# A change to a kernel

A Trainium2 kernel in raw Bass. Each change is traced through the code before it is run; then its result is given, and at the end why.

## The inputs

From the reference program:

~~~python
kernel_name = 'mk_gnn_preln_d2_gnn_r8_f8fe67'
~~~

The reference program's inputs, by name, type and shape:

~~~text
x: float32 [6250, 256]
src: int32 [100000]
dst: int32 [100000]
edge_type_2: int32 [100000]
L0_gnn_mask_embed: float32 [256]
L0_gnn_Wl: float32 [3, 256, 256]
L0_gnn_Wr: float32 [3, 256, 256]
L0_gnn_b: float32 [3, 256]
L0_gnn_gamma: float32 [3, 256]
L0_gnn_beta: float32 [3, 256]
L0_gnn_rmean: float32 [3, 256]
L0_gnn_rvar: float32 [3, 256]
L1_gnn_W_rel: float32 [2, 256, 256]
L1_gnn_b_rel: float32 [2, 256]
L1_gnn_W_ih: float32 [1024, 256]
L1_gnn_b_ih: float32 [1024]
L1_gnn_b_hh: float32 [1024]
L1_gnn_W1: float32 [128, 256]
L1_gnn_b1: float32 [128]
L1_gnn_W2: float32 [128, 128]
L1_gnn_b2: float32 [128]
L1_gnn_W3: float32 [256, 128]
L1_gnn_b3: float32 [256]
~~~

## The kernel

This version passes the check below. Parts that the changes do not touch are left out, as marked.

~~~python
from contextlib import ExitStack
from math import ceil, floor, sqrt
import concourse.bass as bass
from concourse import mybir
F32 = mybir.dt.float32
I32 = mybir.dt.int32
U8 = mybir.dt.uint8
ALU = mybir.AluOpType
ACT = mybir.ActivationFunctionType
AX = mybir.AxisListType
N, E, D = 6250, 100000, 256
P = 128
KD = D // P
TN = 125
TILES = N // TN
LAYERS = 3
EPS = 1e-5
W = D + 2
CHUNKS = -(-E // P)
BLOCKS = -(-CHUNKS // P)
CP = BLOCKS * P
FULL = E // (P * P)
LASTC = CHUNKS - 1 - FULL * P
LASTE = E - (CHUNKS - 1) * P
FAR = 16384.0
J = 18
SMAX = CHUNKS - J
R = 64
RPAD = 66
JP = 20
GRP = 2
XB = 5
STEPS = TILES // XB
PA = 112
FG = 16
FGROUPS = -(-CHUNKS // FG)
FROW0 = RPAD - FG
PER_TILE = E / P / TILES
SPREAD, SLACK = 0.05, 2.0
ROWS_EVERY, ROWS_FROM = 44, 70
ROW_CHUNKS = [*range(ROWS_FROM, CHUNKS, ROWS_EVERY), CHUNKS - 1]
NRC = len(ROW_CHUNKS)
OWN_ROWS = {1: (8, 24), 2: (12, 8, 12), 3: (12, 4, 8)}
OWN_SLOTS = {1: 4, 2: 2, 3: 2}
OWN_SEMS = 4
LOAD = 16
def own_last(L, m):
    return ((m + 1) * P - 1) // sum(OWN_ROWS[L])
def own_begin(L, m):
    return m * P // sum(OWN_ROWS[L])
def own_chunks(L):
    every = ceil(P / sum(OWN_ROWS[L]) * PER_TILE)
    for c0 in range(every, CHUNKS):
        cs = list(range(c0, CHUNKS - J - 12, every))
        if all(s_high(own_last(L, m) + 2) + J <= c and c not in ROW_CHUNKS for m, c in enumerate(cs)):
            break
    u = OWN_SLOTS[L]
    assert all(last_reader(cs[m - u]) <= own_begin(L, m) for m in range(u, len(cs)))
    return every, cs
ROW_SEMS = 8
LU = 4
assert TN * TILES == N and FGROUPS * FG <= CP and FROW0 * W >= TILES * W and LASTE < P
def s_low(t):
    return min(SMAX, max(0, ceil(PER_TILE * t - 0.5 - sqrt(SPREAD * t * (TILES - t) + SLACK) - 1e-3)))
def s_high(t):
    return min(SMAX, floor(PER_TILE * t - 0.5 + sqrt(SPREAD * t * (TILES - t) + SLACK) + 1e-3))
HEADS, LATES = 2, 2
HEAD = s_low(HEADS)
STORED = TILES - LATES
FROM = STORED * TN
LG = 3
LGROUPS = [range(c, min(c + LG, HEAD)) for c in range(0, HEAD, LG)]
LT0, LSTEP = 14, 2
NFIRST = 8
LAST_UNITS = TILES - 5
RELS = 8192.0
def late_group(t):
    return (t - LT0) // LSTEP if t >= LT0 and (t - LT0) % LSTEP == 0 and (t - LT0) // LSTEP < len(LGROUPS) else -1
def heads_of(c):
    return [t for t in range(HEADS) if s_low(t) <= c <= s_high(t) + J - 1]
TAIL0 = CHUNKS // GRP * GRP - (GRP if CHUNKS % GRP == 0 else 0)
GROUPS_OF = [list(range(c, c + GRP)) for c in range(0, TAIL0, GRP)]
GROUPS_OF += [list(range(c, min(c + 2, CHUNKS))) for c in range(TAIL0, CHUNKS, 2)]
MAIN = TAIL0 // GRP
NROWS = R // GRP + len(GROUPS_OF) - MAIN
GROUP_OF = {c: g for g, cs in enumerate(GROUPS_OF) for c in cs}
def shift(L):
    return R // 2 * (L % 2)
def rows_sem(L, c):
    g = GROUP_OF[c]
    return (g + shift(L) // GRP) % (R // GRP) if g < MAIN else R // GRP + g - MAIN
def gathered(L, cs):
    return 16 * len([c for c in cs if c not in by_rows(L)])
def rows_count(L, c):
    mine = rows_sem(L, c)
    return sum(gathered(i, cs) for i in range(L + 1) for g, cs in enumerate(GROUPS_OF)
               if rows_sem(i, cs[0]) == mine and (i, g) <= (L, GROUP_OF[c]))
def row_slot(m):
    return R + m % (RPAD - R)
def slot(L, c):
    return row_slot(ROW_CHUNKS.index(c)) if c in ROW_CHUNKS else (c + shift(L)) % R
def rows_in(m):
    return LASTE if ROW_CHUNKS[m] == CHUNKS - 1 else P
def own_count(L, m):
    return sum(16 * P for i in OWN_CHUNKS for r in range(len(OWN_CHUNKS[i]))
               if r % OWN_SEMS == m % OWN_SEMS and (i, r) <= (L, m))
def row_count(L, m):
    return sum(16 * rows_in(r) for i in range(L + 1) for r in range(NRC)
               if r % ROW_SEMS == m % ROW_SEMS and (i, r) <= (L, m))
UNITS = []
for c0 in range(0, CHUNKS, LU):
    UNITS.append((c0, [c for c in range(c0, min(c0 + LU, CHUNKS)) if c not in ROW_CHUNKS]))
    UNITS += [(c, [c]) for c in range(c0, min(c0 + LU, CHUNKS)) if c in ROW_CHUNKS]
def units_to(c):
    return max(u + 1 for u, (_, cs) in enumerate(UNITS) if min(cs) <= c)
def units_of(t):
    first, last = (units_to(min(s_high(i) + J - 1, CHUNKS - 1)) if i >= 0 else 0 for i in (t - 1, t))
    return range(first, last)
def last_reader(c):
    return max(t for t in range(TILES) if s_low(t) <= c)
OWN_EVERY = {i: own_chunks(i)[0] for i in OWN_ROWS}
OWN_CHUNKS = {i: own_chunks(i)[1] for i in OWN_ROWS}
def by_rows(L):
    return ROW_CHUNKS + OWN_CHUNKS.get(L, [])
def freed_by(L, c):
    if c >= R:
        return L * TILES + last_reader(c - R) + 1
    held = max(i for i in range(CHUNKS) if (i + shift(L - 1)) % R == (c + shift(L)) % R)
    return (L - 1) * TILES + last_reader(held) + 1
def gnn(nc, x, src, dst, rel, mask_embed, Wl, Wr, b, gamma, beta, rmean, rvar,
        WrelT, b_rel, WihT, b_ih, b_hh, W1T, b1, W2T, b2, W3T, b3, out):
    ctx = ExitStack()
    with ctx:
        ctx.enter_context(nc.allow_non_contiguous_dma(reason="bias columns and row ends: a few elements"))
        def sb(name, shape, dt=F32):
            return ctx.enter_context(nc.sbuf_tensor(name, shape, dt))
        def sem(name):
            return ctx.enter_context(nc.semaphore(name))
        H = [nc.dram_tensor(f"h{i}_dram", (N, D), F32, kind="Internal").ap() for i in range(LAYERS)]
        MSG = nc.dram_tensor("msg_dram", (2 * N, D), F32, kind="Internal").ap()
        msg_nrd = MSG.rearrange("(n r) d -> n r d", r=2)
        ident = sb("ident", [P, P])
        ones = sb("ones", [P, P])
        bound = sb("bound", [P, TILES + 1])
        eps_col = sb("eps_col", [P, 1])
        trow = sb("trow", [1, TILES])
        wl = sb("wl", [P, LAYERS, KD, D])
        wr = sb("wr", [P, LAYERS, KD, D])
        zrow = sb("zrow", [1, LAYERS * D])
        wrel = sb("wrel", [P, 2, KD, D])
        brelc = sb("brelc", [P, 2, KD])
        brelr = sb("brelr", [1, 2, D])
        wih = sb("wih", [P, KD, 4 * D])
        bihc = sb("bihc", [P, 2, 8])
        w1 = sb("w1", [P, KD, P])
        w2 = sb("w2", [P, P])
        w3 = sb("w3", [P, D])
        b12 = sb("b12", [P, 2])
        b3r = sb("b3r", [1, D])
        idx0 = sb("idx0", [P, CP], I32)
        idx1 = sb("idx1", [P, CP], I32)
        dstf = sb("dstf", [P, CP])
        poff = sb("poff", [32 * LAYERS + 1, TILES * JP], I32)
        srow = sb("srow", [1, TILES], I32)
        flags = sb("flags", [1, 1], I32)
        both = sb("both", [P, RPAD * W + 3840])
        ring = both[:, 0:RPAD * W]
        Hs = sb("Hs", [P, TILES * D])
        onehot = sb("onehot", [P, 2, J, TN])
        rdeg = sb("rdeg", [P, TILES])
        aggn = sb("aggn", [P, 2, D])
        xt = sb("xt", [P, 2, D])
        tT = sb("tT", [P, 2, 4, TN])
        stat = sb("stat", [P, 2, 12])
        idx_st = sb("idx_st", [P, FG], I32)
        idx_first = sb("idx_first", [P, NFIRST], I32)
        ust = sb("ust", [P, 2, LU, 6])
        umv = sb("umv", [P, 2, LU, 2])
        usc = sb("usc", [P, 2, 2, LU])
        sidx = sb("sidx", [32 * 3 + len(OWN_CHUNKS[3]), 2, P], I32)
        sidx_sp = sidx[0:NRC, :, :]
        sidx_own = {i: sidx[32 * i:32 * i + len(OWN_CHUNKS[i]), :, :] for i in OWN_CHUNKS}
        lns = sb("lns", [TN, XB, 6])
        lnm = sb("lnm", [TN, XB, 3])
        scr = both[:, RPAD * W:RPAD * W + 3840]
        def cut(at, n):
            return scr[:, at:at + n]
        hn = cut(0, D)
        tTh = cut(256, 2 * TN).rearrange("p (k n) -> p k n", k=2)
        y1 = cut(506, 4 * TN).rearrange("p (k n) -> p k n", k=4)
        msg = cut(1006, 4 * D).rearrange("p (q r d) -> p q r d", q=2, r=2)
        gate = cut(0, 6 * TN).rearrange("p (k n) -> p k n", k=6)
        cc = cut(750, 2 * TN).rearrange("p (k n) -> p k n", k=2)
        ct = cut(1000, 2 * TN).rearrange("p (k n) -> p k n", k=2)
        hid = cut(1250, 2 * TN).rearrange("p (k n) -> p k n", k=2)
        z12 = cut(1500, 2 * TN).rearrange("p (k n) -> p k n", k=2)
        ot = cut(1750, 2 * D).rearrange("p (q d) -> p q d", q=2)
        late_dst = cut(0, LG * HEADS * TN).rearrange("p (c h n) -> p c h n", h=HEADS, n=TN)
        late_src = cut(LG * HEADS * TN, 4 * LG * TN).rearrange("p (i c n) -> p i c n", i=4, n=TN)
        edge_row = [cut(2262 + HEAD * k, HEAD).bitcast(I32) for k in range(2)]
        own_at = {i: [(0 if i == 1 else 2320) + D * u for u in range(OWN_SLOTS[i])] for i in OWN_SLOTS}
        src_rel, is_late = cut(2400, HEAD), cut(2440, HEAD)
        late_of = cut(2840, 4 * HEADS * TN).rearrange("p (i h n) -> p i h n", i=4, h=HEADS)
        assert LG * (HEADS + 4) * TN <= 2300 and HEAD <= 40 and LATES * 2 == 4 and LATES <= STORED
        bn = wih[:, :, :].rearrange("p k n -> p (k n)")[:, 0:2 * LAYERS * D].rearrange("p (k d) -> p k d", k=2)
        bnrow = scr[0:1, 0:2 * LAYERS * D].rearrange("p (k d) -> p k d", k=2)
        maskb = xt[0:TN, 1, :]
        hot_flat = onehot[:, :, :, :].rearrange("p q j n -> p (q j n)")
        def edge_block(k, dt=None):
            a = hot_flat[:, k * CP:(k + 1) * CP]
            if dt is not None:
                a = a.bitcast(dt)
            return a.rearrange("p (j e) -> p j e", e=P)
        ei_dst, ei_src, ei_rel = (edge_block(k, I32) for k in range(3))
        ef_dst, ef_src = edge_block(3), edge_block(4)
        e_late = (STEPS - 2) * XB * D
        junk = Hs[:, e_late:e_late + BLOCKS * (P - 1)].rearrange("p (j e) -> p j e", e=P - 1)
        ef_msg = Hs[:, e_late + XB * D:e_late + XB * D + CP].rearrange("p (j e) -> p j e", e=P)
        before = cut(2 * CP, TILES * BLOCKS).rearrange("p (t j) -> p t j", j=BLOCKS)
        until = cut(2 * CP + 350, TILES * BLOCKS).rearrange("p (t j) -> p t j", j=BLOCKS)
        bad = cut(2 * CP + 700, 1)
        row = [scr[0:1, 2 * CP + 710 + 50 * k:2 * CP + 760 + 50 * k] for k in range(6)]
        fl = scr[0:1, 2 * CP + 1010:2 * CP + 1020]
        jrow = scr[0:1, 2 * CP + 1020:2 * CP + 1020 + 450]
        slot_of = wrel[0:32 * LAYERS + 1, :, :, :].rearrange("p r k n -> p (r k n)")[:, 0:CHUNKS].bitcast(I32)
        assert 2 * CP + 1470 <= 3840 and TILES * BLOCKS == 350
        ht = hot_flat[:, J * TN:J * TN + D]
        acc = ring
        ps = [ctx.enter_context(nc.psum_tensor(f"ps{q}", [P, 512], F32)) for q in range(2)]
        pA = ctx.enter_context(nc.psum_tensor("pA", [P, 512], F32))
        pB = ctx.enter_context(nc.psum_tensor("pB", [P, 512], F32))
        pC = ctx.enter_context(nc.psum_tensor("pC", [P, 512], F32))
        pD = ctx.enter_context(nc.psum_tensor("pD", [P, 512], F32))
        pE = ctx.enter_context(nc.psum_tensor("pE", [P, 512], F32))
        pI = ctx.enter_context(nc.psum_tensor("pI", [P, 512], F32))
# ... lines 236 to 256 left out
        N_EARLY, N_LATE = 16 * len(early_w), 16 * len(late_w)
        N_CONST = 6
# ... lines 259 to 353 left out
        def ready(eng, s, n):
            if n > 0:
                eng.wait_ge(s, n)
        def held(eng, s, n):
            eng.wait_ge(s, n)
            if not isinstance(n, int):
                eng.sem_inc(g_held, 1)
        def flag_of(eng):
            eng.wait_ge(s_tab, 1)
            return eng.value_load(flags[0:1, 0:1], min_val=0, max_val=1)
        def hs(t):
            return Hs[0:TN, bass.ds(t * D, D)]
        def stored(t):
            return s_st[t % 2] if t < STORED else s_end
        def all_stored(eng, L):
            for q in range(2):
                eng.wait_ge(s_st[q], 32 * L * STORED // 2)
            eng.wait_ge(s_end, 32 * LATES * L)
        def buffer_stored(eng, L, t):
            if t < 2:
                eng.wait_ge(s_end, 32 * LATES * L)
            else:
                eng.wait_ge(s_st[t % 2], 32 * (L * STORED // 2 + t // 2))
        def store_rows(eng, to, frm, t, landed):
            eng.dma_start(to[bass.ds(t * TN, PA)], frm[0:PA]).then_inc(landed, 16)
            eng.dma_start(to[bass.ds(t * TN + PA, TN - PA)], frm[PA:TN]).then_inc(landed, 16)
        def pe_turn(pe, L, k, q, h):
            pe.wait_ge(s_aggn, k + 1)
            for m in range(4 if L < LAYERS else 2):
                frm = aggn[0:TN, q, (m % 2) * P:(m % 2 + 1) * P] if m < 2 else h[:, (m % 2) * P:(m % 2 + 1) * P]
                i = pe.transpose(pA[:, m * TN:(m + 1) * TN], frm, ident[0:TN, 0:TN])
            i.then_inc(s_tr, 1)
        def pe_z(pe, L, k, q):
            pe.wait_ge(s_trc, k + 1)
            for m in range(4):
                w = (wl if m < 2 else wr)[:, L, m % 2, :]
                pe.matmul(pB[0:TN, 0:D], tT[:, q, m, :], w, start=(m == 0), stop=False)
            pe.matmul(pB[0:TN, 0:D], ones[0:1, 0:TN], zrow[0:1, L * D:(L + 1) * D],
                      start=False, stop=True).then_inc(s_z, 1)
        def pe_turn_h(pe, t):
            pe.wait_ge(s_hn, t + 1)
            for m in range(2):
                i = pe.transpose(pE[:, m * TN:(m + 1) * TN], hn[0:TN, m * P:(m + 1) * P], ident[0:TN, 0:TN])
            i.then_inc(s_trh, 1)
        def pe_y1(pe, t):
            pe.wait_ge(s_trhc, t + 1)
            for c in range(4):
                r, m = c // 2, c % 2
                for k in range(2):
                    i = pe.matmul(pC[:, c * TN:(c + 1) * TN], wrel[:, r, k, m * P:(m + 1) * P],
                                  tTh[:, k, :], start=(k == 0), stop=(k == 1))
            i.then_inc(s_y1, 1)
        def pe_y2(pe, t):
            pe.wait_ge(s_y1c, t + 1)
            for r in range(2):
                o = pD[0:TN, r * D:(r + 1) * D]
                for k in range(2):
                    pe.matmul(o, y1[:, 2 * r + k, :], wrel[:, r, k, :], start=(k == 0), stop=False)
                i = pe.matmul(o, ones[0:1, 0:TN], brelr[0:1, r, :], start=False, stop=True)
            i.then_inc(s_y2, 1)
        def pe_gates(pe, k, q):
            pe.wait_ge(s_trc, k + 1)
            for c, g in enumerate((0, 1, 4, 5, 6, 7)):
                o = pB[:, c * TN:(c + 1) * TN] if c < 4 else pC[:, (c - 4) * TN:(c - 3) * TN]
                for m in range(2):
                    i = pe.matmul(o, wih[:, m, g * P:(g + 1) * P], tT[:, q, m, :],
                                  start=(m == 0), stop=(m == 1))
                if c == 3:
                    i.then_inc(s_zin, 1)
            i.then_inc(s_z, 1)
        def pe_w1(pe, t):
            pe.wait_ge(s_hid, t + 1)
            for m in range(2):
                i = pe.matmul(pD[:, 0:TN], w1[:, m, :], hid[:, m, :], start=(m == 0), stop=(m == 1))
            i.then_inc(s_w1, 1)
        def pe_w2(pe, t):
            pe.wait_ge(s_w1c, t + 1)
            pe.matmul(pD[:, P:P + TN], w2[:, :], z12[:, 0, :], start=True, stop=True).then_inc(s_w2, 1)
        def pe_w3(pe, t):
            pe.matmul(pE[0:TN, 0:D], ones[0:1, 0:TN], b3r[0:1, :], start=True, stop=False)
            pe.wait_ge(s_w2c, t + 1)
            pe.matmul(pE[0:TN, 0:D], z12[:, 1, :], w3[:, :], start=False, stop=True).then_inc(s_w3, 1)
        def act_turned(a, L, k, q):
            a.wait_ge(s_tr, k + 1)
            n = 4 if L < LAYERS else 2
            a.copy(tT[:, q, 0:n, :], pA[:, 0:n * TN].rearrange("p (k n) -> p k n", k=n)).then_inc(s_trc, 1)
        def act_norm(a, t, q, h):
            a.wait_ge(s_var, t * 2 + 2)
            a.activation(stat[0:TN, q, 8:9], stat[0:TN, q, 7:8], ACT.Sqrt, bias=eps_col[0:TN, :])\
                .then_inc(s_sd, 1)
            a.wait_ge(s_nrm, t * 2 + 2)
            a.activation(hn[0:TN, :], h, ACT.Relu, bias=stat[0:TN, q, 10:11], scale=stat[0:TN, q, 9:10])\
                .then_inc(s_hn, 1)
        def act_turned_h(a, t):
            a.wait_ge(s_trh, t + 1)
            a.copy(tTh[:, :, :], pE[:, 0:2 * TN].rearrange("p (k n) -> p k n", k=2)).then_inc(s_trhc, 1)
        def act_y1(a, t):
            a.wait_ge(s_y1, t + 1)
            for c in range(4):
                i = a.activation(y1[:, c, :], pC[:, c * TN:(c + 1) * TN], ACT.Relu,
                                 bias=brelc[:, c // 2, c % 2:c % 2 + 1])
            i.then_inc(s_y1c, 1)
        def act_y2(a, t, q):
            a.wait_ge(s_y2, t + 1)
            a.activation(msg[0:TN, q, :, :], pD[0:TN, :].rearrange("p (r d) -> p r d", r=2), ACT.Relu)\
                .then_inc(s_y2c, 1)
        def act_gates(a, k, t):
            a.wait_ge(s_zin, t + 1)
            for c, (g, f) in enumerate(((0, ACT.Sigmoid), (1, ACT.Sigmoid), (4, ACT.Tanh),
                                        (5, ACT.Tanh), (6, ACT.Sigmoid), (7, ACT.Sigmoid))):
                p = pB[:, c * TN:(c + 1) * TN] if c < 4 else pC[:, (c - 4) * TN:(c - 3) * TN]
                if c == 4:
                    a.wait_ge(s_z, k + 1)
                i = a.activation(gate[:, c, :], p, f, bias=bihc[:, 0, g:g + 1])
            i.then_inc(s_gatec, 1)
            a.wait_ge(s_cell, t + 1)
            a.activation(ct[:, :, :], cc[:, :, :], ACT.Tanh).then_inc(s_cellt, 1)
        def act_w1(a, t):
            a.wait_ge(s_w1, t + 1)
            a.activation(z12[:, 0, :], pD[:, 0:TN], ACT.Relu, bias=b12[:, 0:1]).then_inc(s_w1c, 1)
        def act_w2(a, t):
            a.wait_ge(s_w2, t + 1)
            a.activation(z12[:, 1, :], pD[:, P:P + TN], ACT.Relu, bias=b12[:, 1:2]).then_inc(s_w2c, 1)
        def dve_degree(v, t, count):
            inv = rdeg[0:TN, bass.ds(t, 1)]
            v.tensor_scalar(inv, count, 1.0, None, ALU.max).then_inc(s_deg, 1)
            held(v, s_deg, t * 2 + 1)
            v.reciprocal(inv, inv).then_inc(s_deg, 1)
            v.wait_ge(s_deg, t * 2 + 2)
        def dve_aggn(v, L, t, q, total):
            inv = rdeg[0:TN, bass.ds(t, 1)]
            if L < LAYERS:
                v.tensor_scalar(aggn[0:TN, q, :], total, inv, None, ALU.mult).then_inc(s_aggn, 1)
            else:
                v.tensor_copy(aggn[0:TN, q, :], total).then_inc(s_aggn, 1)
        def dve_new(v, k, t):
            v.wait_ge(s_z, k + 1)
            v.scalar_tensor_tensor(hs(t), pB[0:TN, 0:D], 0.0, hs(t), ALU.max, ALU.add).then_inc(s_new, 1)
        def dve_x1(v, k, t, q, qx):
            v.wait_ge(s_z, k + 1)
            v.tensor_tensor(pB[0:TN, 0:D], pB[0:TN, 0:D], xt[0:TN, qx, :], ALU.add).then_inc(s_add, 1)
            v.wait_ge(s_add, t + 1)
            v.tensor_tensor(hs(t), pB[0:TN, 0:D], hs(t), ALU.add).then_inc(s_new, 1)
            held(v, s_new, k + 1)
            v.bn_stats(stat[0:TN, q, 0:6], hs(t)).then_inc(s_var, 1)
            held(v, s_var, t * 2 + 1)
            v.bn_aggr(stat[0:TN, q, 6:8], stat[0:TN, q, 0:6]).then_inc(s_var, 1)
        def dve_norm(v, t, q):
            held(v, s_sd, t + 1)
            v.reciprocal(stat[0:TN, q, 9:10], stat[0:TN, q, 8:9]).then_inc(s_nrm, 1)
            v.wait_ge(s_nrm, t * 2 + 1)
            v.scalar_tensor_tensor(stat[0:TN, q, 10:11], stat[0:TN, q, 6:7], -1.0, stat[0:TN, q, 9:10],
                                   ALU.mult, ALU.mult).then_inc(s_nrm, 1)
        def dve_cells(v, t):
            v.wait_ge(s_gatec, t + 1)
            v.tensor_tensor(cc[:, :, :], gate[:, 0:2, :], gate[:, 2:4, :], ALU.mult).then_inc(s_cell, 1)
        def dve_hidden(v, t):
            v.wait_ge(s_cellt, t + 1)
            v.tensor_tensor(hid[:, :, :], gate[:, 4:6, :], ct[:, :, :], ALU.mult).then_inc(s_hid, 1)
        def dve_out(v, t, q):
            v.wait_ge(s_w3, t + 1)
            v.tensor_tensor(ot[0:TN, q, :], pE[0:TN, 0:D], hs(t), ALU.add).then_inc(s_new, 1)
# ... lines 516 to 520 left out
            def load_x(q):
                for p0, p1 in ((0, PA), (PA, TN)):
                    sp.dma_start(hsv[p0:p1, q * XB:(q + 1) * XB, :], xv[q, p0:p1, :, :]).then_inc(s_x[q], 16)
# ... lines 524 to 590 left out
            def iota(ap, pattern, base, cm):
                g.iota(ap, pattern=pattern, base=base, channel_multiplier=cm,
                       allow_small_or_imprecise_dtypes=True).then_inc(s_const, 1)
# ... lines 594 to 599 left out
            def gather(L, c, table, idx):
                at = slot(L, c) * W
                g.indirect_dma_start(ring[:, at:at + D], None, table,
                                     bass.IndirectOffsetOnAxis(idx[:, c:c + 1], 0))\
                    .then_inc(s_rows[rows_sem(L, c)], 16)
# ... lines 605 to 651 left out
        def _(a):
            def edges(ei, of, landed):
                a.dma_start(ei[:, 0:FULL, :], of[0:FULL * P * P].rearrange("(j p e) -> p j e", p=P, e=P))\
                    .then_inc(landed, 16)
            def edge_ends(ei, of, landed):
                a.dma_start(ei[0:LASTC, FULL, :], of[FULL * P * P:(CHUNKS - 1) * P]
                            .rearrange("(p e) -> p e", e=P)).then_inc(landed, 16)
                a.dma_start(ei[LASTC:LASTC + 1, FULL, 0:LASTE], of[(CHUNKS - 1) * P:E]
                            .rearrange("(a e) -> a e", a=1)).then_inc(landed, 16)
            tables = ((ei_src, src, s_e_src), (ei_dst, dst, s_e_dst), (ei_rel, rel, s_e_rel))
            for table in tables:
                edges(*table)
            a.wait_ge(s_pad, 3)
            for table in tables:
                edge_ends(*table)
            for k, of in enumerate((src, rel)):
                e0 = (ROWS_FROM + 1 - ROWS_EVERY) * P
                a.dma_start(sidx_sp[NRC - 1:NRC, k, :], of[E - P:E].rearrange("(a e) -> a e", a=1))\
                    .then_inc(s_sidx_in, 16)
                a.dma_start(sidx_sp[0:NRC - 1, k, :], of[e0:e0 + (NRC - 1) * ROWS_EVERY * P]
                            .rearrange("(m c e) -> m c e", c=ROWS_EVERY, e=P)[:, ROWS_EVERY - 1, :])\
                    .then_inc(s_sidx_in, 16)
                for i, cs in OWN_CHUNKS.items():
                    e0 = (cs[0] + 1 - OWN_EVERY[i]) * P
                    if k == 0 or i == LAYERS:
                        a.dma_start(sidx_own[i][:, k, :], of[e0:e0 + len(cs) * OWN_EVERY[i] * P]
                                    .rearrange("(m c e) -> m c e", c=OWN_EVERY[i], e=P)[:, OWN_EVERY[i] - 1, :])\
                            .then_inc(s_sidx_in, 16)
            a.wait_ge(s_e_src, 48)
            a.copy(ef_src, ei_src).then_inc(s_f_src, 1)
            for turned, frm, to, done in ((s_t_src, (pA, pB), idx0, s_idx0), (s_t_msg, (pC, pD), idx1, s_idx1)):
                a.wait_ge(turned, 1)
                a.copy(to[:, 0:512], frm[0][:, 0:512]).then_inc(done, 1)
                a.copy(to[:, 512:CP], frm[1][:, 0:CP - 512]).then_inc(done, 1)
            a.wait_ge(s_const, N_CONST + 2)
            def norm_rows(q):
                a.wait_ge(s_lnstat, q + 1)
                a.activation(lnm[:, :, 2:3], lnm[:, :, 1:2], ACT.Sqrt, bias=eps_col[0:TN, :]).then_inc(s_lnsq, 1)
                a.wait_ge(s_lnr, q + 1)
                for i in range(XB):
                    t = q * XB + i
                    done = a.activation(hs(t), hs(t), ACT.Relu, bias=lnm[:, i, 0:1], scale=lnm[:, i, 2:3])
                done.then_inc(s_lnh, 1)
            def fold_root():
                a.wait_ge(s_early, N_EARLY)
                a.activation(pC[:, 0:512], bn[:, 0, 0:512], ACT.Sqrt, bias=eps_col[:, :]).then_inc(s_bnsq, 1)
                a.activation(pD[:, 0:256], bn[:, 0, 512:768], ACT.Sqrt, bias=eps_col[:, :]).then_inc(s_bnsq, 1)
            def unit_root(u):
                a.wait_ge(s_uv, u + 1)
                ready(a, s_lnc, u - 1)
                a.activation(usc[:, u % 2, 0, :], umv[:, u % 2, :, 1], ACT.Sqrt, bias=eps_col[:, :]).then_inc(s_usq, 1)
            def unit_rows(u):
                c0, cs = UNITS[u]
                a.wait_ge(s_ur, u + 1)
                for c in cs:
                    rows = ring[:, slot(0, c) * W:slot(0, c) * W + D]
                    i = a.activation(rows, rows, ACT.Relu, bias=usc[:, u % 2, 1, c - c0:c - c0 + 1],
                                     scale=usc[:, u % 2, 0, c - c0:c - c0 + 1])
                i.then_inc(s_lnc, 1)
            def units(us):
                for u in us:
                    if u == us[0]:
                        unit_root(u)
                    if u + 1 in us:
                        unit_root(u + 1)
                    unit_rows(u)
            def own_rows(L, t, place):
                if L not in OWN_CHUNKS:
                    return
                nodes, table = (N, (x, H[1], H[2])[L]) if L < LAYERS else (2 * N, MSG)
                flat = table.rearrange("(a n) d -> a (n d)", a=1).bitcast(U8)
                at = t * sum(OWN_ROWS[L]) + sum(OWN_ROWS[L][:place])
                end = min(at + OWN_ROWS[L][place], P * len(OWN_CHUNKS[L]))
                if t == 0 and place == 0:
                    all_stored(a, L)
                while at < end:
                    m, p0 = at // P, at % P
                    n = min(end - at, P - p0, LOAD)
                    at += n
                    at0 = own_at[L][m % OWN_SLOTS[L]]
                    if p0 == 0 and m >= OWN_SLOTS[L]:
                        a.wait_ge(s_agg, L * TILES + last_reader(OWN_CHUNKS[L][m - OWN_SLOTS[L]]) + 1)
                    _, rows = nc.values_load_multi_w_load_instructions(
                        sidx_own[L][m:m + 1, L // LAYERS, p0:p0 + n], engines=(mybir.EngineType.Activation,),
                        min_val=0, max_val=(nodes - 1) * 4 * D,
                        skip_runtime_bounds_check_because="the indices of the edges' sources")
                    for e in range(n):
                        a.dma_start(scr[p0 + e:p0 + e + 1, at0:at0 + D].bitcast(U8),
                                    flat[:, bass.ds(rows[e], 4 * D)]).then_inc(s_own[m % OWN_SEMS], 16)
            general = flag_of(a)
            a.wait_ge(s_sidx, 5)
            with a.If(general == 0):
                norm_rows(0)
                units(units_of(0)[:3])
                fold_root()
                units(units_of(0)[3:])
                units(units_of(1))
                for L in range(LAYERS + 1):
                    if L == LAYERS - 1:
                        a.wait_ge(s_late, N_LATE)
                    if L == LAYERS:
                        a.wait_ge(s_bih, 1)
                    for t in range(TILES):
                        k = L * TILES + t
                        q = k % 2
                        if L == 1 and t == 1:
                            a.wait_ge(s_off, TILES)
                            for to, frm in late_w:
                                a.dma_start(to, frm).then_inc(s_late, 16)
                        if L == LAYERS - 2 and t == TILES - 2:
                            for u in range(2):
                                a.dma_start(xt[0:TN, u, :], x[u * TN:(u + 1) * TN, :]).then_inc(s_xt[u], 16)
                        ready(a, s_z, k - 1)
                        act_turned(a, L, k, q)
                        own_rows(L, t, 0)
                        if L == 0 and t + 1 < STEPS:
                            norm_rows(t + 1)
                        if L == 0 and late_group(t - 2 * LSTEP) == len(LGROUPS) - 1:
                            a.wait_ge(s_lmm, len(LGROUPS))
                            for i, p in ((0, pC), (2, pD)):
                                a.copy(late_of[0:TN, i:i + 2, :, :].rearrange("p i h n -> p (i h n)"),
                                       p[0:TN, 0:2 * HEADS * TN]).then_inc(s_lof, 1)
                        if L == 0 and t >= LAST_UNITS:
                            a.wait_ge(s_new, k + 1)
                            store_rows(a, H[1], Hs[:, t * D:(t + 1) * D], t, stored(t))
                        if L == 0 and t + 2 < TILES:
                            units(units_of(t + 2))
                        if L == LAYERS - 1:
                            ready(a, s_trh, t)
                            act_norm(a, t, q, hs(t))
                            ready(a, s_y1, t)
                            act_turned_h(a, t)
                            own_rows(L, t, 1)
                            ready(a, s_y2, t)
                            act_y1(a, t)
                            own_rows(L, t, 2)
                            if t + 2 < TILES:
                                a.wait_ge(s_add, t + 1)
                                a.dma_start(xt[0:TN, t % 2, :], x[(t + 2) * TN:(t + 3) * TN, :])\
                                    .then_inc(s_xt[t % 2], 16)
                            if t >= 2:
                                buffer_stored(a, L, t)
                            act_y2(a, t, q)
                            a.wait_ge(s_y2c, t + 1)
                            store_rows(a, msg_nrd, msg[:, q, :, :], t, stored(t))
                        elif L == 0 and t >= LAST_UNITS:
                            continue
                        elif L < LAYERS:
                            a.wait_ge(s_new, k + 1)
                            store_rows(a, H[L + 1], Hs[:, t * D:(t + 1) * D], t, stored(t))
                            own_rows(L, t, 1)
                        else:
                            ready(a, s_hid, t)
                            if t == 0:
                                a.wait_ge(s_end, 32 * LATES * LAYERS)
                            act_gates(a, k, t)
                            ready(a, s_w2, t)
                            act_w1(a, t)
                            ready(a, s_w3, t)
                            act_w2(a, t)
                            own_rows(L, t, 1)
                            a.wait_ge(s_new, k + 1)
                            store_rows(a, out, ot[:, q, :], t, stored(t))
                            own_rows(L, t, 2)
            with a.If(general > 0):
                for q in range(STEPS):
                    norm_rows(q)
                fold_root()
                a.wait_ge(s_fold, 1)
                for to, frm in late_w:
                    a.dma_start(to, frm).then_inc(s_late, 16)
                for L in range(LAYERS + 1):
                    if L == LAYERS - 1:
                        a.wait_ge(s_late, N_LATE)
                    if L == LAYERS:
                        a.wait_ge(s_bih, 1)
                        a.wait_ge(s_idx1, 2)
                    idx = idx0 if L < LAYERS else idx1
                    with a.Fori(0, FGROUPS) as i:
                        a.wait_ge(g_grp, i + (L * FGROUPS + 1))
                        a.copy(idx_st[:, :], idx[:, bass.ds(i * FG, FG)]).then_inc(g_idx, 1)
                    with a.Fori(0, TILES) as t:
                        k = t + L * TILES
                        a.wait_ge(g_done, k + 1)
                        act_turned(a, L, k, 0)
                        if L == LAYERS - 1:
                            act_norm(a, t, 0, hs(t))
                            act_turned_h(a, t)
                            act_y1(a, t)
                            act_y2(a, t, 0)
                        if L == LAYERS:
                            act_gates(a, k, t)
                            act_w1(a, t)
                            act_w2(a, t)
        @block.vector
        def _(v):
            dv = 0
            def step(i):
                nonlocal dv
                i.then_inc(s_dv, 1)
                dv += 1
            def own():
                v.wait_ge(s_dv, dv)
            v.wait_ge(s_e_dst, 48)
            v.tensor_copy(ef_dst, ei_dst).then_inc(s_f_dst, 1)
            v.wait_ge(s_e_src, 48)
            v.wait_ge(s_e_rel, 48)
            v.scalar_tensor_tensor(ef_msg, ei_src, 2.0, ei_rel, ALU.mult, ALU.add).then_inc(s_f_msg, 1)
            v.wait_ge(s_f_dst, 1)
            v.scalar_tensor_tensor(junk, ef_dst[:, :, 0:P - 1], 1.0, ef_dst[:, :, 1:P], ALU.mult, ALU.is_gt,
                                   accum_out=bad).then_inc(s_cnt, 1)
            v.wait_ge(s_const, N_CONST + 2)
            v.tensor_tensor(before, ef_dst[:, :, P - 1:P].rearrange("p j a -> p a j")
                            .to_broadcast([P, TILES, BLOCKS]),
                            bound[:, 0:TILES].unsqueeze(2).to_broadcast([P, TILES, BLOCKS]), ALU.is_lt)\
                .then_inc(s_cnt, 1)
            v.tensor_tensor(until, ef_dst[:, :, 0:1].rearrange("p j a -> p a j").to_broadcast([P, TILES, BLOCKS]),
                            bound[:, 1:TILES + 1].unsqueeze(2).to_broadcast([P, TILES, BLOCKS]), ALU.is_lt)\
                .then_inc(s_cnt, 1)
            def norm_rows(q):
                v.wait_ge(s_x[q], 32)
                ready(v, s_lnh, q)
                for i in range(XB):
                    step(v.bn_stats(lns[:, i, :], hs(q * XB + i)))
                own()
                for i in range(XB):
                    last = v.bn_aggr(lnm[:, i, 0:2], lns[:, i, :])
                last.then_inc(s_lnstat, 1)
                v.wait_ge(s_lnsq, q + 1)
                step(v.reciprocal(lnm[:, :, 2:3], lnm[:, :, 2:3]))
                own()
                v.scalar_tensor_tensor(lnm[:, :, 0:1], lnm[:, :, 0:1], -1.0, lnm[:, :, 2:3],
                                       ALU.mult, ALU.mult).then_inc(s_lnr, 1)
            v.wait_ge(s_t_dst, 1)
            v.tensor_copy(dstf[:, 0:512], ps[0][:, 0:512]).then_inc(s_dstf, 1)
            v.tensor_copy(dstf[:, 512:CP], ps[1][:, 0:CP - 512]).then_inc(s_dstf, 1)
            first_of, last_of, span, far_off, drift, limit = row
# ... lines 889 to 958 left out
            with v.If(general == 0):
                def hot(k):
                    t = k % TILES
                    ready(v, s_agg, k - 1)
                    s = v.value_load(srow[0:1, t:t + 1], min_val=0, max_val=SMAX)
                    if k < TILES:
                        v.tensor_copy(poff[:, t * JP:t * JP + J], slot_of[:, bass.ds(s, J)]).then_inc(s_off, 1)
                    v.scalar_tensor_tensor(
                        onehot[:, k % 2, :, :],
                        dstf[:, bass.ds(s, J)].unsqueeze(2).to_broadcast([P, J, TN]), bound[:, t:t + 1],
                        pI[:, 0:TN].unsqueeze(1).to_broadcast([P, J, TN]),
                        ALU.subtract, ALU.is_equal).then_inc(s_hot, 1)
                un = 0
                slots = ring[:, :].rearrange("p (r w) -> p r w", w=W)
                def unit_stats(u):
                    nonlocal un
                    c0, cs = UNITS[u]
                    for c in cs:
                        if c in ROW_CHUNKS:
                            m = ROW_CHUNKS.index(c)
                            v.wait_ge(s_row[m % ROW_SEMS], row_count(0, m))
                        else:
                            v.wait_ge(s_rows[rows_sem(0, c)], rows_count(0, c))
                        v.bn_stats(ust[:, u % 2, c - c0, :], ring[:, slot(0, c) * W:slot(0, c) * W + D]).then_inc(s_un, 1)
                        un += 1
                    v.wait_ge(s_un, un)
                    for c in cs:
                        i = v.bn_aggr(umv[:, u % 2, c - c0, :], ust[:, u % 2, c - c0, :])
                    i.then_inc(s_uv, 1)
                def unit_scales(u):
                    nonlocal un
                    c0, cs = UNITS[u]
                    n = len(cs) if cs[0] in ROW_CHUNKS else min(LU, CHUNKS - c0)
                    root, shift = usc[:, u % 2, 0, 0:n], usc[:, u % 2, 1, 0:n]
                    marks = slots[:, slot(0, cs[0]) if n == 1 else c0 % R:, D + 1][:, 0:n]
                    v.tensor_scalar(marks, idx0[:, c0:c0 + n], 0, None, ALU.is_equal).then_inc(s_un, 1)
                    un += 1
                    v.wait_ge(s_usq, u + 1)
                    ready(v, s_lnc, u - 1)
                    v.reciprocal(root, root).then_inc(s_un, 1)
                    v.wait_ge(s_un, un + 1)
                    v.scalar_tensor_tensor(root, idx0[:, c0:c0 + n], 0.0, root, ALU.is_gt, ALU.mult).then_inc(s_un, 1)
                    v.wait_ge(s_un, un + 2)
                    v.scalar_tensor_tensor(shift, umv[:, u % 2, 0:n, 0], -1.0, root, ALU.mult, ALU.mult)\
                        .then_inc(s_ur, 1)
                    un += 2
                def units(us):
                    for u in us:
                        if u == us[0]:
                            unit_stats(u)
                        if u + 1 in us:
                            unit_stats(u + 1)
                        unit_scales(u)
                lv = 0
                def late_step(i):
                    nonlocal lv
                    i.then_inc(s_lv, 1)
                    lv += 1
                def late_begin():
                    late_step(v.memset(pC[:, 0:2 * HEADS * TN], 0.0))
                    late_step(v.memset(pD[:, 0:2 * HEADS * TN], 0.0))
                    late_step(v.scalar_tensor_tensor(src_rel, idx0[:, 0:HEAD], -2.0, idx1[:, 0:HEAD], ALU.mult, ALU.add))
                    late_step(v.tensor_scalar(is_late, idx0[:, 0:HEAD], FROM, None, ALU.is_ge))
                    v.wait_ge(s_lv, lv)
                    late_step(v.scalar_tensor_tensor(src_rel, src_rel, RELS, idx0[:, 0:HEAD], ALU.mult, ALU.add))
                    v.wait_ge(s_lv, lv)
                def late_ends(g):
                    cs = LGROUPS[g]
                    n = len(cs)
                    c0, c1 = cs[0], cs[-1] + 1
                    iota = pI[:, 0:TN].unsqueeze(1).to_broadcast([P, n, TN])
                    for h in sorted({h for c in cs for h in heads_of(c)}):
                        late_step(v.scalar_tensor_tensor(
                            late_dst[:, 0:n, h, :], dstf[:, c0:c1].unsqueeze(2).to_broadcast([P, n, TN]),
                            float(h * TN), iota, ALU.subtract, ALU.is_equal))
                    for i in range(4):
                        late_step(v.scalar_tensor_tensor(
                            late_src[:, i, 0:n, :], src_rel[:, c0:c1].unsqueeze(2).to_broadcast([P, n, TN]),
                            FROM + i // 2 * TN + RELS * (i % 2), iota, ALU.subtract, ALU.is_equal))
                    v.wait_ge(s_lv, lv)
                    v.sem_inc(s_lin, 1)
                def late_rows():
                    for k, idx in enumerate((idx0, idx1)):
                        v.scalar_tensor_tensor(edge_row[k], is_late, -float((k + 1) * LATES * TN), idx[:, 0:HEAD],
                                               ALU.mult, ALU.add).then_inc(s_lidx, 1)
                    late_step(v.scalar_tensor_tensor(dstf[:, 0:HEAD], is_late, FAR, dstf[:, 0:HEAD],
                                                     ALU.mult, ALU.add))
                    v.wait_ge(s_lv, lv)
                v.memset(umv[:, :, :, :], 1.0).then_inc(s_un, 1)
                un += 1
                v.wait_ge(s_un, un)
                v.wait_ge(s_t_src, 1)
                v.wait_ge(s_t_msg, 1)
                norm_rows(0)
                hot(0)
                hot(1)
                units(units_of(0)[:3])
                fold()
                units(units_of(0)[3:])
                units(units_of(1))
                for L in range(LAYERS + 1):
                    if L == LAYERS - 1:
                        v.wait_ge(s_late, N_LATE)
                        v.tensor_tensor(bihc[:, 0, :], bihc[:, 0, :], bihc[:, 1, :], ALU.add).then_inc(s_bih, 1)
                    for t in range(TILES):
                        k = L * TILES + t
                        q = k % 2
                        v.wait_ge(s_agg, k + 1)
                        ready(v, s_tr, k - 1)
                        if L == 0:
                            dve_degree(v, t, ps[q][0:TN, D:D + 1])
                            v.tensor_copy(stat[0:TN, q, 0:1], ps[q][0:TN, D + 1:W]).then_inc(s_cnt0, 1)
                            v.wait_ge(s_cnt0, t * 2 + 1)
                            v.scalar_tensor_tensor(ps[q][0:TN, 0:D], maskb, stat[0:TN, q, 0:1], ps[q][0:TN, 0:D],
                                                   ALU.mult, ALU.add).then_inc(s_cnt0, 1)
                            v.wait_ge(s_cnt0, t * 2 + 2)
                        dve_aggn(v, L, t, q, ps[q][0:TN, 0:D])
                        if k + 2 < (LAYERS + 1) * TILES:
                            hot(k + 2)
                        if L == 0 and t + 1 < STEPS:
                            norm_rows(t + 1)
                        if L == 0 and t >= LAST_UNITS:
                            dve_new(v, k, t)
                        if L == 0 and t + 2 < TILES:
                            units(units_of(t + 2))
                        if L == 0 and t >= LAST_UNITS:
                            continue
                        if L < LAYERS - 1:
                            dve_new(v, k, t)
                            if L == 0 and t == LT0 - 1:
                                late_begin()
                            if L == 0 and late_group(t) >= 0:
                                ready(v, s_lmm, late_group(t))
                                late_ends(late_group(t))
                            if L == 0 and late_group(t - LSTEP) == len(LGROUPS) - 1:
                                late_rows()
                        elif L == LAYERS - 1:
                            v.wait_ge(s_xt[t % 2], 16 * (t // 2 + 1))
                            dve_x1(v, k, t, q, t % 2)
                            ready(v, s_hn, t - 1)
                            dve_norm(v, t, q)
                        else:
                            dve_cells(v, t)
                            ready(v, s_w1, t)
                            dve_hidden(v, t)
                            buffer_stored(v, L, t)
                            dve_out(v, t, q)
            with v.If(general > 0):
                dv = dv_setup
                for c in range(R):
                    if c not in ROW_CHUNKS:
                        v.wait_ge(s_rows[rows_sem(0, c)], rows_count(0, c))
                for q in range(STEPS):
                    norm_rows(q)
                fold()
                v.sem_inc(g_grp, 1)
                v.sem_inc(g_acc, 1)
                v.wait_ge(s_t_src, 1)
                v.wait_ge(s_t_msg, 1)
                v.wait_ge(s_const, N_CONST + 2)
                for L in range(LAYERS + 1):
                    if L == LAYERS - 1:
                        v.wait_ge(s_late, N_LATE)
                        v.tensor_tensor(bihc[:, 0, :], bihc[:, 0, :], bihc[:, 1, :], ALU.add).then_inc(s_bih, 1)
                    v.memset(acc[0:TN, 0:TILES * W], 0.0).then_inc(g_zero, 1)
                    v.wait_ge(g_zero, L + 1)
                    with v.Fori(0, FGROUPS) as i:
                        with v.Fori(0, TILES) as t:
                            m = i * TILES + t + L * FGROUPS * TILES
                            v.wait_ge(g_sum, m + 1)
                            v.scalar_tensor_tensor(
                                onehot[:, 0, 0:FG, :],
                                dstf[:, bass.ds(i * FG, FG)].unsqueeze(2).to_broadcast([P, FG, TN]),
                                bound[:, bass.ds(t, 1)],
                                pI[:, 0:TN].unsqueeze(1).to_broadcast([P, FG, TN]),
                                ALU.subtract, ALU.is_equal).then_inc(g_hot, 1)
                            v.wait_ge(g_sum, m + 2)
                            v.wait_ge(g_acc, m + 1)
                            total = acc[0:TN, bass.ds(t * W, W)]
                            v.tensor_tensor(total, ps[0][0:TN, 0:W], total, ALU.add).then_inc(g_acc, 1)
                        v.wait_ge(g_acc, i * TILES + (L * FGROUPS * TILES + TILES + 1))
                        v.sem_inc(g_grp, 1)
                    with v.Fori(0, TILES) as t:
                        k = t + L * TILES
                        v.wait_ge(g_done, k + 1)
                        v.tensor_copy(ht[0:TN, :], hs(t)).then_inc(g_ht, 1)
                        if L == 0:
                            dve_degree(v, t, acc[0:TN, bass.ds(t * W + D, 1)])
                        dve_aggn(v, L, t, 0, acc[0:TN, bass.ds(t * W, D)])
                        if L < LAYERS - 1:
                            dve_new(v, k, t)
                        elif L == LAYERS - 1:
                            v.wait_ge(g_xt, t * 16 + 16)
                            dve_x1(v, k, t, 0, 0)
                            dve_norm(v, t, 0)
                        else:
                            dve_cells(v, t)
                            dve_hidden(v, t)
                            dve_out(v, t, 0)
        @block.tensor
        def _(pe):
            pe.wait_ge(s_const, N_CONST + 2)
            def turn(ef, to):
                for j in range(BLOCKS):
                    i = pe.transpose(to[j // 4][:, (j % 4) * P:(j % 4 + 1) * P], ef[:, j, :], ident[:, :])
                return i
            pe.wait_ge(s_f_dst, 1)
            turn(ef_dst, ps).then_inc(s_t_dst, 1)
            pe.wait_ge(s_f_src, 1)
            turn(ef_src, (pA, pB)).then_inc(s_t_src, 1)
            pe.wait_ge(s_f_msg, 1)
            turn(ef_msg, (pC, pD)).then_inc(s_t_msg, 1)
            pe.wait_ge(s_cnt, 3)
            pe.matmul(pE[0:1, 0:TILES * BLOCKS], ones[:, 0:1], before.rearrange("p t j -> p (t j)"),
                      start=True, stop=True)
            pe.matmul(pI[0:1, 0:TILES * BLOCKS], ones[:, 0:1], until.rearrange("p t j -> p (t j)"),
                      start=True, stop=True)
            pe.matmul(pE[0:1, 400:401], ones[:, 0:1], bad, start=True, stop=True).then_inc(s_cnts, 1)
            pe.wait_ge(s_dstf, 2)
            pe.matmul(ps[0][0:1, 0:448], ident[:, P - 1:P], dstf[:, 0:448], start=True, stop=True)
            pe.matmul(ps[1][0:1, 0:448], ident[:, P - 1:P], dstf[:, 448:CP], start=True, stop=True)\
                .then_inc(s_last, 1)
            general = flag_of(pe)
            pe.wait_ge(s_idx0, 2)
            pe.wait_ge(s_idx1, 2)
            with pe.If(general == 0):
                def stages(L, t):
                    k = L * TILES + t
                    q = k % 2
                    def turn_rows():
                        ready(pe, s_trc, k)
                        pe_turn(pe, L, k, q, Hs[0:TN, t * D:(t + 1) * D])
                    def z():
                        ready(pe, s_new, k)
                        pe_z(pe, L, k, q)
                    def turn_h():
                        ready(pe, s_trhc, t)
                        pe_turn_h(pe, t)
                    def hidden1():
                        ready(pe, s_y1c, t)
                        pe_y1(pe, t)
                    def hidden2():
                        ready(pe, s_y2c, t)
                        pe_y2(pe, t)
                    def gates():
                        ready(pe, s_gatec, t)
                        pe.wait_ge(s_new, LAYERS * TILES)
                        pe_gates(pe, k, q)
                    def mlp1():
                        ready(pe, s_w2c, t)
                        pe_w1(pe, t)
                    def mlp3():
                        pe.wait_ge(s_new, k)
                        pe_w3(pe, t)
# ... lines 1213 to 1217 left out
                def late_counts(g):
                    pe.wait_ge(s_lin, g + 1)
                    for c in LGROUPS[g]:
                        hs_of = heads_of(c)
                        h0, h1 = hs_of[0], hs_of[-1] + 1
                        for i in range(4):
                            o = (pC, pD)[i // 2]
                            at = (i % 2) * HEADS * TN
                            mm = pe.matmul(o[0:TN, at + h0 * TN:at + h1 * TN], late_src[:, i, c - LGROUPS[g][0], :],
                                           late_dst[:, c - LGROUPS[g][0], h0:h1, :].rearrange("p h n -> p (h n)"),
                                           start=False, stop=False, skip_group_check=True)
                    mm.then_inc(s_lmm, 1)
# ... lines 1230 to 1327 left out
_NAMES = ["x", "src", "dst", "edge_type_2", "L0_gnn_mask_embed", "L0_gnn_Wl", "L0_gnn_Wr", "L0_gnn_b",
# ... lines 1329 to 1331 left out
_TURNED = ("L1_gnn_W_rel", "L1_gnn_W_ih", "L1_gnn_W1", "L1_gnn_W2", "L1_gnn_W3")
def kernel(**inputs):
# ... lines 1334 to 1339 left out
    for name in _NAMES:
# ... lines 1341 to 1345 left out
        args.append(nc.dram_tensor(f"in_{name}_dram", a.shape, _mybir.dt.from_np(a.dtype),
                                   kind="ExternalInput").ap())
    args.append(nc.dram_tensor("out_0_dram", (N, D), _mybir.dt.float32, kind="ExternalOutput").ap())
# ... lines 1349 to 1352 left out
~~~

## The check

Each version is built for the chip and then run in the instruction-level simulator with its race detector on. The run must end, and the outputs must be finite and agree with the reference within bounds. A version can fail by a data race, a semaphore race, a deadlock, NaN or inf, wrong values, a read of memory that it has not written, or a refusal by the build. The simulator fills memory that was never written with NaN and refuses most reads of bytes that still belong to an earlier tile. The race detector takes semaphore waits and drains, with what follows from them, as order. Queue order serves between TensorE's matmuls and transposes, except in the row-tile case below; on another engine it does not order a compute instruction's write after an earlier compute instruction's read, whatever the distance. It also counts as data races, when nothing orders them, two engines on one PSUM bank and 32-partition quadrant, reads included; two matmuls from different row tiles of one tiling mode into one bank and quadrant; and two Pool instructions in which different Q7 cores both read or both write the same 16 partitions, the cores being counted from each operand's start partition. A wait on an engine's compute instruction covers its earlier compute instructions. Most reads of SBUF or PSUM bytes last written under another tensor's name are refused, padding included.

## Change 1, to the kernel above

~~~diff
--- before.py
+++ after.py
@@ -73,6 +73,7 @@
 LT0, LSTEP = 14, 2
 NFIRST = 8
 LAST_UNITS = TILES - 5
+EARLY_UNITS = 3
 RELS = 8192.0
 def late_group(t):
     return (t - LT0) // LSTEP if t >= LT0 and (t - LT0) % LSTEP == 0 and (t - LT0) // LSTEP < len(LGROUPS) else -1
@@ -113,6 +114,10 @@
     UNITS += [(c, [c]) for c in range(c0, min(c0 + LU, CHUNKS)) if c in ROW_CHUNKS]
 def units_to(c):
     return max(u + 1 for u, (_, cs) in enumerate(UNITS) if min(cs) <= c)
+def units_at(t):
+    if t == TILES - 4:
+        return units_of(t + 2)[:EARLY_UNITS]
+    return units_of(TILES - 2)[EARLY_UNITS:] if t == TILES - 3 else units_of(t + 2)
 def units_of(t):
     first, last = (units_to(min(s_high(i) + J - 1, CHUNKS - 1)) if i >= 0 else 0 for i in (t - 1, t))
     return range(first, last)
@@ -764,6 +769,8 @@
                         ready(a, s_z, k - 1)
                         act_turned(a, L, k, q)
                         own_rows(L, t, 0)
+                        if L == 0 and t == TILES - 3:
+                            units(units_at(t))
                         if L == 0 and t + 1 < STEPS:
                             norm_rows(t + 1)
                         if L == 0 and late_group(t - 2 * LSTEP) == len(LGROUPS) - 1:
@@ -774,8 +781,8 @@
                         if L == 0 and t >= LAST_UNITS:
                             a.wait_ge(s_new, k + 1)
                             store_rows(a, H[1], Hs[:, t * D:(t + 1) * D], t, stored(t))
-                        if L == 0 and t + 2 < TILES:
-                            units(units_of(t + 2))
+                        if L == 0 and t + 2 < TILES and t != TILES - 3:
+                            units(units_at(t))
                         if L == LAYERS - 1:
                             ready(a, s_trh, t)
                             act_norm(a, t, q, hs(t))
@@ -1073,14 +1080,16 @@
                                                    ALU.mult, ALU.add).then_inc(s_cnt0, 1)
                             v.wait_ge(s_cnt0, t * 2 + 2)
                         dve_aggn(v, L, t, q, ps[q][0:TN, 0:D])
+                        if L == 0 and t == TILES - 3:
+                            units(units_at(t))
                         if k + 2 < (LAYERS + 1) * TILES:
                             hot(k + 2)
                         if L == 0 and t + 1 < STEPS:
                             norm_rows(t + 1)
                         if L == 0 and t >= LAST_UNITS:
                             dve_new(v, k, t)
-                        if L == 0 and t + 2 < TILES:
-                            units(units_of(t + 2))
+                        if L == 0 and t + 2 < TILES and t != TILES - 3:
+                            units(units_at(t))
                         if L == 0 and t >= LAST_UNITS:
                             continue
                         if L < LAYERS - 1:
~~~

### Trace

Step 1. The hunks in order.
- Constants: a new Python integer, `EARLY_UNITS = 3`.
- Helpers: a new `units_at(t)`, which selects ranges of layer 0 normalisation units.
- ACT, layer 0, t = 47: `units(units_at(t))` is added after `own_rows(L, t, 0)` and before the H[1] store. It touches ring rows, `usc`, `s_usq` and `s_lnc`.
- ACT, later place: `units(units_of(t + 2))` becomes `units(units_at(t))` and excludes t = 47.
- DVE, layer 0, t = 47: the call is added after `dve_aggn` and before `hot(k + 2)`. It touches ring marks, `ust`, `umv`, `usc`, `s_un`, `s_uv` and `s_ur`.
- DVE, later place: the same replacement and exclusion as on ACT.

Step 2. Constants by hand. CHUNKS = ceil(100000/128) = 782, TILES = 50, PER_TILE = 15.625, J = 18 and SMAX = 764. ROW_CHUNKS runs 70, 114, ..., 730, 774, and then 781.

The upper chunk for a tile is `s_high(t) + J - 1`:
- t = 46: 718.25 + sqrt(11.2) = 721.6, so 721 + 17 = 738.
- t = 47: 733.875 + sqrt(9.05) = 736.88, so 736 + 17 = 753.
- t = 48: 749.5 + sqrt(6.8) = 752.1, so 752 + 17 = 769.
- t = 49: capped at 764, so 764 + 17 = 781.

Step 3. Units near the end. UNITS steps by four chunks, with row chunks split out.
- `units_of(48)` covers units whose first chunk is above 753 and at most 769. These start at 756, 760, 764 and 768, which makes four units with no row chunk among them.
- `units_of(49)` covers first chunks above 769 and up to 781. These are [772, 773, 775], [774], [776..779], [780] and [781], which makes five units.

Step 4. Which units does each trip issue after the change?
- First trips: `units_of(0)` and `units_of(1)` come before the loop. t = 0 gives `units_of(2)`, as before.
- Middle trip, t = 20: `units_at(20)` falls through to `units_of(22)`, unchanged.
- t = 45: `units_of(47)`, unchanged.
- t = 46 = TILES - 4: `units_of(48)[:3]`, the units at 756, 760 and 764.
- t = 47 = TILES - 3: `units_of(TILES - 2)[EARLY_UNITS:]` is `units_of(48)[3:]`, only the unit at 768.
- t = 48 and t = 49: `t + 2 < TILES` is false, and the early call needs t = 47.

The old t = 47 trip issued `units_of(49)`. Does any printed line still issue it? The conditional returns the tail of `units_of(48)` in its place, and no other call reaches index 49. The last five units are therefore issued on neither DVE nor ACT.

Step 5. What the missing units did. For chunks 772 to 781:
- `unit_stats` waited on `s_rows` or `s_row` and took statistics.
- `unit_scales` wrote the mark column D + 1.
- `unit_rows` rewrote the ring rows with ReLU of the scaled value and added one to `s_lnc` per unit, through `i.then_inc(s_lnc, 1)`.

No other printed instruction increments `s_lnc`. Its final value falls from len(UNITS) to len(UNITS) - 5.

Step 6. Who needs those units? Tile 49 of layer 0 aggregates a window of J = 18 chunks. `s_high(49)` = SMAX = 764 makes that window reach chunk 781, and the last edges of a graph sorted by destination belong to it. TensorE reads ring rows that ACT rewrote, so it needs an ACT-side signal. The increment attached to those writes is `s_lnc`. The aggregation body of `stages` is left out, so its exact wait is not printed. Since the base passes the race detector, this cross-engine read has to be ordered after the ACT write.

A wait for the unit count through `units_of(49)` can never be met with five increments missing. TensorE would then stop before `s_agg` reaches 50. DVE at t = 49 sits in `v.wait_ge(s_agg, k + 1)` with k = 49, and ACT at t = 49 sits in `act_turned` for `s_tr`. That is a hang in the fast branch.

Step 7. Could another signal have ordered that read? ACT's `s_trc` increment of trip 48 comes after the old units of trip 47 in program order, and a wait on it would cover them. If the hidden wait used only that, tile 49 would read raw x rows and stale marks. The outcome would then be an unordered read against the gather, or wrong values. A wait counted on `s_lnc` is the natural one, because `units_of(t)` returns exactly the bound for it.

Step 8. Does moving the unit at 768 create a cycle of its own? ACT at t = 47 first does `act_turned`, which waits for `s_tr` ≥ 48 from `pe_turn`, and `pe_turn` waits for `s_aggn` ≥ 48. DVE issues `dve_aggn(47)` before its early units, so that part closes. Previously all of `units_of(48)` followed ACT's turn of tile 46. Now unit 768 follows the turn of tile 47. If TensorE queues tile 48's aggregation, with its unit wait, ahead of the turn of tile 47, it waits for an ACT step that itself waits for TensorE. The interleaving is in left-out lines, so this stays open. It would also end in a hang, one tile earlier.

Step 9. Is the DVE and ACT handshake inside the early call sound? Both engines call the same ranges: `unit_stats` raises `s_uv`, `unit_root` waits u + 1 and raises `s_usq`, `unit_scales` waits for it and raises `s_ur`, and `unit_rows` waits for that. The first unit of each list primes the pair on both engines, so a one-unit list works. The buffers alternate on u % 2 with `ready(..., s_lnc, u - 1)`, where all preceding units were issued. No stall arises here.

Step 10. `hot(49)` now follows the early unit on DVE. It waits `s_agg` ≥ 48, meaning tile 47 is aggregated, and trip 47 has already waited for that count. The H[1] store on ACT still waits `s_new` ≥ 48 from `dve_new`, which DVE reaches after `hot(49)`. Neither depends on ACT's later work, and no operand is new to any engine.

Step 11. Weighing. The certain fault is the loss of all five units of `units_of(49)`, which holds for any data in the fast branch. Its most probable first effect is TensorE waiting for `s_lnc` increments that never come, at tile 49 or already at tile 48 by step 8. A race or wrong values would follow only if the unseen wait is of another kind. The forecast is a deadlock.

Verdict before the run: it deadlocks (chance of passing: 3 in 100).

### Result

The version deadlocked.

~~~text
DeadlockException: Deadlock detected!
simulate(): machine quiescent with 6 timeline(s) still parked — deadlock:
  The program has branches, so an instruction said to be still to come may never run.
  Core 0: PE is stuck at I-100553 (FusedRegOps, just before kernel.py:1283): s_lnc (Sem167) is 209 and must be >= 210. Everything found on this core that adds to it has run; ACT I-38981 (Activation, kernel.py:713) is the last in program order.
  Core 0: DVE is stuck at I-60059 (EventSemaphore, just before kernel.py:484): s_agg (Sem203) is 49 and must be >= 50. PE I-72807 (Matmult, kernel.py:1283) would add 1, but comes 19 instructions after I-100553, where PE is stuck; 150 more instructions would add to it.
  Core 0: ACT is stuck at I-38993 (TensorCopy, kernel.py:444): s_tr (Sem206) is 49 and must be >= 50. PE I-72813 (Matmult, kernel.py:389) would add 1, but comes 24 instructions after I-100553, where PE is stuck; 154 more instructions would add to it.
  Core 0: PL is stuck at I-29863 (RegisterMove, just before kernel.py:607): s_agg (Sem203) is 49 and must be >= 50. PE I-72807 (Matmult, kernel.py:1283) would add 1, but comes 19 instructions after I-100553, where PE is stuck; 150 more instructions would add to it.
  Core 0: SP is stuck at I-6898 (TensorLoad, kernel.py:555): s_end (Sem156) is 32 and must be >= 64. ACT I-38995 (DMACopy, kernel.py:383) would add 16, but comes 1 instruction after I-38993, where ACT is stuck; 13 more instructions would add to it.
~~~

## Trying a fix

Steps 4 to 6 found it: at t = 47 `units_at` drops `units_of(49)`. UNITS holds 214 entries, so `s_lnc` ends at 209, and PE waits for 210. DVE, PL, ACT and SP wait behind it. The repair must issue those five after the unit at 768, in the early call.

~~~diff
--- before.py
+++ after.py
@@ -118,5 +118,5 @@
     if t == TILES - 4:
         return units_of(t + 2)[:EARLY_UNITS]
-    return units_of(TILES - 2)[EARLY_UNITS:] if t == TILES - 3 else units_of(t + 2)
+    return range(units_of(TILES - 2)[EARLY_UNITS], len(UNITS)) if t == TILES - 3 else units_of(t + 2)
 def units_of(t):
     first, last = (units_to(min(s_high(i) + J - 1, CHUNKS - 1)) if i >= 0 else 0 for i in (t - 1, t))
~~~

DVE and ACT both take the list from `units_at`, so units 208 to 213 run once each and `s_lnc` reaches 214. The last units now precede `hot(49)` and `dve_new(47)`. Their ring slots last held chunks read up to tile 46, and DVE has already waited for `s_agg` ≥ 48. Left-out loads could still wait on later DVE work, which seems unlikely. The run passed the point that step 8 left open, so a pass is expected. Chance of passing: 91 in 100.

The patched version passed the check.

The run confirms that with all 214 increments every wait is met; the patched version was not run on a chip. The patch cures the fault and keeps the change's split, but tile 47's H[1] store, `hot(49)` and `dve_new(47)` now follow six units. "must issue those five [...] in the early call" is too strict: the later call, which ran `units_of(49)` before, could also issue them.

## Why change 1 failed

The deciding rule is a count, from code and message: a wait above the sum of all increments is never met. Before the change, the calls ahead of the loop and the call for `t + 2` together walked every range of `units_of`, so the list was complete on both engines. A chip would hang too, since the Trainium skill's hang-debugging page names unsatisfiable semaphore waits as a cause.

The trace in hindsight. The forecast of a deadlock was right. Step 4 decided it, and step 5 supplied the missing increments. Step 6 rested on a left-out aggregation wait, and the message confirms that PE waits on `s_lnc` for it. Step 6 is wrong about the place: line 1283 lies in the left-out lines after `late_counts`, not in the body of `stages`. The count is 210, which the first missing unit would have brought, and not 214, the end of `units_of(49)`, which steps 6 and 7 took as the bound. This also settles step 7: the read is not guarded by `s_trc` alone. The doubt of step 8, a cycle at tile 48, is settled as well: `s_agg` and `s_tr` both reached 49, so tile 48 was aggregated and turned. The patched version keeps that early unit in the same place and ends.

To carry over. When a change splits one trip's list of work and moves part of it between loop trips, list every index that each trip now issues and compare the total with the count that the consumer waits for, above all in a trip whose old call is switched off.
